# Two attention layers followed by a routed four-expert feed-forward with layer norms

A Trainium2 kernel in raw Bass, and a series of changes to it. Each change is traced through the code, then its result is given.

The kernel runs a sixteen-head attention over 2048 tokens, a second sixteen-head attention with small heads, and a feed-forward in which each token uses one of four experts. The tensor body issues all matmuls and transposes. Most results pass through three PSUM banks named `ring`, which keys take in the order of the list `USES`: a key's place gives its bank by `USE[key] % RING` and its count on `full` and `free` by `USE[key] // RING + 1`. The scalar body does exponentials, copies and the experts' Relu, the vector body does maxima, biases, statistics and expert sums, Pool does splits, the experts' masked bias rows and norms in SBUF, and the sync body moves data. All ordering between engines comes from semaphores, and results that an engine reads back itself are ordered by `link`, by a wait on a counter it has raised, or by way of another engine that has waited for them.

## The inputs

The reference program's inputs, by name, type and shape:

~~~text
L0_attn_x: float32 [1, 2048, 128]
L0_attn_W_qkv: float32 [128, 3072]
L0_attn_b_qkv: float32 [3072]
L0_attn_W_out: float32 [1024, 128]
L0_attn_b_out: float32 [128]
L0_ffn_Wq: float32 [128, 128]
L0_ffn_bq: float32 [128]
L0_ffn_Wk: float32 [128, 128]
L0_ffn_bk: float32 [128]
L0_ffn_Wv: float32 [128, 128]
L0_ffn_bv: float32 [128]
L0_ffn_Wo: float32 [128, 128]
L0_ffn_bo: float32 [128]
L0_ffn_router_w: float32 [128, 1]
L0_ffn_router_b: float32 [1]
L0_ffn_W1: float32 [4, 128, 512]
L0_ffn_b1: float32 [4, 512]
L0_ffn_W2: float32 [4, 512, 128]
L0_ffn_b2: float32 [4, 128]
L0_ffn_ln1_g: float32 [128]
L0_ffn_ln1_b: float32 [128]
L0_ffn_ln2_g: float32 [128]
L0_ffn_ln2_b: float32 [128]
~~~

## The kernel

This version passes the check below. Parts that the changes do not touch are left out, as marked.

~~~python
from contextlib import ExitStack
import numpy as np
import concourse.bass as bass
from concourse import mybir
F32 = mybir.dt.float32
F32R = mybir.dt.float32r
I32 = mybir.dt.int32
ACT = mybir.ActivationFunctionType
ALU = mybir.AluOpType
AX = mybir.AxisListType
S = 2048
DM = 128
NT = S // 128
CW = 512
NC = S // CW
QT = CW // 128
EPS = 1e-5
H1, D1 = 16, 64
PAIRS = H1 // 2
CHUNKS1 = PAIRS * NC
LAST1 = CHUNKS1 - 1
STEPS1 = NT // 2
SCALE1 = D1 ** -0.5
SLOTS1 = 8
POOL_ADDS = 11
DVE_ADDS = 4
LAST_POOL_ADDS = 7
LAST_DVE_ADDS = 7
H2, D2 = 16, 8
GROUPS = H2 // 4
# ... lines 31 to 33 left out
VW = 16
MROW = 3 * D2
E, FF = 4, 512
FT = FF // 128
# ... lines 38 to 40 left out
RING = 3
COUPLES = [(q, kc) for kc in range(NC) for q in range(QT)]
# ... lines 43 to 57 left out
def recip_quarters(k, j):
    if k < LAST1:
        return [j - 2] if 2 <= j < 2 + QT else []
    return {2: [0, 1], 3: [2, 3]}.get(j, [])
# ... lines 62 to 82 left out
def start1():
    tiles = [[("couple", 0, q, kc) for q in range(QT)] for kc in range(NC)]
    early = [("couple", 1, *c) for c in COUPLES[:EARLY1]]
    return ([("T", c) for c in range(NC)] + [("Q", 0), ("K", 0, 0), ("V", 0, 0), ("V", 0, 1), ("K", 0, 1)] + tiles[0]
            + [("K", 0, 2)] + tiles[1] + [("K", 0, 3), ("V", 0, 2), ("V", 0, 3)] + tiles[2] + [("Q", 1)] + tiles[3]
            + [("rows",)] + early[:3] + [("fin", 0)] + early[3:])
def uses1():
    uses = []
    def use(it):
        if it[0] == "couple":
            uses.extend([("max", *it[1:], h) for h in range(2)])
        else:
            uses.append(it)
# ... lines 96 to 111 left out
SPLIT_BY_DVE = [("K2", 0, 3)]
EARLY2 = STEPS2 - MAX2_STEPS
def tiles2(n, t):
    to = n + 1 if t < MAX2_STEPS else n + 2
    q, kc = divmod((t + EARLY2) % STEPS2, NC)
    if to >= BLOCKS2:
        return [], []
    return [(to, h, q, kc) for h in (2, 3)], [(to, h, q, kc) for h in (0, 1)]
def experts(c):
    items = [("h", c, 0, f) for f in range(FT)]
    for e in range(E):
        for q in range(QT):
            items.append(("yo", c, e, q))
            if e + 1 < E:
                items.append(("h", c, e + 1, q))
    return items
FF_STEPS = (2, 4, 5, 6, 7, 8, 9, 10, 11, 13, 14)
def items2(n, t):
    c, g = divmod(n, GROUPS)
    items = []
    if n < 2:
        if n == 0 and t in (3, 6):
            items.append(("V2", {3: 2, 6: 3}[t]))
        if t in (5, 7, 8, 9):
            items.append(("K2", n + 2, (5, 7, 8, 9).index(t)))
    if t == 1 and n > 0:
        items.append(("o", n - 1))
    if t == 4 and n + 2 < BLOCKS2:
        items.append(("Q2", n + 2))
    if t == MAX2_STEPS and n + 1 < BLOCKS2:
        items.append(("fin2", n + 1))
    if c > 0:
        if g == 0:
            items += {5: [("ot", c - 1)], 7: [("wo", c - 1)], 14: [("xt", c - 1)], 15: [("rk", c - 1)]}.get(t, [])
        elif t in FF_STEPS:
            k = FF_STEPS.index(t) + len(FF_STEPS) * (g - 1)
            items += experts(c - 1)[k:k + 1]
    return items
def start2():
    def tiles(kc):
        return [("max2", 0, h, q, kc) for q in range(QT) for h in (2, 3, 0, 1)]
    early = [("max2", 1, h, 0, kc) for kc in range(NC) for h in (2, 3, 0, 1)]
    return ([("sums", LAST1)] + tiles(2)[:6] + [("y", LAST1)] + tiles(2)[6:] + [("T2", 3), ("K2", 0, 3)] + early[:4]
            + tiles(3) + early[4:8] + [("fin2", 0), ("K2", 1, 3)] + early[8:])
def end2():
    c = NC - 1
    return [("o", BLOCKS2 - 1), ("ot", c), ("wo", c), ("xt", c), ("rk", c)] + experts(c)
def uses2():
    uses = start2()
    for n in range(BLOCKS2):
        for t in range(STEPS2):
            for couple in tiles2(n, t):
                uses += [("max2", *x) for x in couple]
            uses += items2(n, t)
    return uses + end2()
USES = uses1() + uses2()
USE = {key: n for n, key in enumerate(USES)}
assert len(USE) == len(USES)
assert all(("h", c, e, f) in USE and ("yo", c, e, f) in USE for c in range(NC) for e in range(E) for f in range(FT))
def build(nc, x, w_pairs, wout_pairs, bqk_pairs, bv_pairs, b_out, pos, wqk_groups, wv2, bqk_groups, bv2,
          parts, w_o, b_o, router_w, router_b, w1, b1, w2, b2, ln1_g, ln1_b, ln2_g, ln2_b, identity, out):
    ctx = ExitStack()
    with ctx:
        def sb(name, shape, dt=F32):
            return ctx.enter_context(nc.sbuf_tensor(name, shape, dt))
        def sem(name):
            return ctx.enter_context(nc.semaphore(name))
# ... lines 179 to 221 left out
        stats = sb("stats", [128, NT, 6])
        credit = stats[:].rearrange("p t n -> p (t n)")
        mv = sb("mv", [128, NT, 2])
        std = sb("std", [128, NT])
        rstd = sb("rstd", [128, NT])
        prob_flat = prob[:].rearrange("p s h n -> p (s h n)")
        prob2 = prob_flat[:, 0:4096].rearrange("p (a r k n) -> p a r k n", a=2, r=2, k=2)
        hid = prob_flat[:, 4096:8192].rearrange("p (a f n) -> p a f n", a=2, f=FT)
        w2_sb = sb("w2_sb", [128, E, FT, 128])
        ff = sb("ff", [128, 2, QT, DM])
        own_row = sb("own_row", [128, QT, DM])
        xn_tok = prob_flat[:, 0:2048].rearrange("p (t n) -> p t n", t=NT)
        ot = sb("ot", [128, 2, CW])
        tail_rows = sb("tail_rows", [128, 5 + E, DM])
        b1_sb = sb("b1_sb", [128, E * FT])
        rb_sb = sb("rb_sb", [128, 1])
        wo_sb = sb("wo_sb", [128, DM])
        rw_sb = sb("rw_sb", [128, 1])
        keys = sb("keys", [128, 4, NT])
        keys_i = sb("keys_i", [128, NT], I32)
        mask = sb("mask", [128, E, NT])
        sc = [ctx.enter_context(nc.psum_tensor(f"scores{h}", [128, 2, CW], F32)) for h in range(2)]
        acc_o = ctx.enter_context(nc.psum_tensor("acc_o", [128, CW], F32))
        ring = [ctx.enter_context(nc.psum_tensor(f"ring{n}", [128, CW], F32)) for n in range(RING)]
# ... lines 246 to 251 left out
        sc_ready = [sem(f"sc_ready{u}") for u in range(2)]
        exp_done, pv_done, o_copied = sem("exp_done"), sem("pv_done"), sem("o_copied")
        pool_acc, dve_acc = sem("pool_acc"), sem("dve_acc")
        rec_ready, onorm_ready, row_ready = sem("rec_ready"), sem("onorm_ready"), sem("row_ready")
        mx_ready, m_dma = sem("mx_ready"), sem("m_dma")
        qh_ready, kh_ready, kl_ready = sem("qh_ready"), sem("kh_ready"), sem("kl_ready")
        blank = sem("blank")
        ld2, w1_ld, ld3 = sem("ld2"), sem("w1_ld"), sem("ld3")
        stats2, rstd_ready, s_ready, x1b_ready, s_row = sem("stats2"), sem("rstd_ready"), sem("s_ready"), sem("x1b_ready"), sem("s_row")
        v2_ones, q2_ready, rounded_ready = sem("v2_ones"), sem("q2_ready"), sem("rounded_ready")
        k2_ready = [sem(f"k2_ready{g}") for g in range(GROUPS)]
        sc2_ready = [sem(f"sc2_ready{u}") for u in range(2)]
        exp2_done = [sem(f"exp2_done{u}") for u in range(2)]
        pv2_done, o2_copied, rs2_ready = sem("pv2_done"), sem("o2_copied"), sem("rs2_ready")
        mx2_ready, m2_dma = sem("mx2_ready"), sem("m2_dma")
        pool_own = sem("pool_own")
        stats3, stats4, rstd3, rstd4 = sem("stats3"), sem("stats4"), sem("rstd3"), sem("rstd4")
        x_ready, mask_ready, ff_ready = sem("x_ready"), sem("mask_ready"), sem("ff_ready")
        out_ready, out_dma = sem("out_ready"), [sem(f"out_dma{a}") for a in range(2)]
        def bank_of(key):
            return USE[key] % RING
        def nth(key):
            return USE[key] // RING + 1
        def wait_full(engine, key):
            engine.wait_ge(full[bank_of(key)], nth(key))
        def wait_free(engine, key):
            engine.wait_ge(free[bank_of(key)], nth(key))
        def pool_adds(T):
            return POOL_ADDS * (T // NT) + max(T % NT, 1)
        def dve_adds(T):
            return DVE_ADDS * (T // NT) + T % NT - POOL_ADDS
        block = ctx.enter_context(nc.Block())
        @block.tensor
        def _(pe):
            def begin(key):
                n = USE[key]
                if n >= RING:
                    pe.wait_ge(free[n % RING], n // RING)
                return ring[n % RING]
            def end(last, key):
                last.then_inc(full[bank_of(key)], 1)
            def half(h):
                return slice(64 * h, 64 * h + 64)
            def tokens1(c):
                bank = begin(("T", c))
                for q in range(QT):
                    last = nc.tensor.transpose(bank[:, q * 128:(q + 1) * 128], xn_tok[:, c * QT + q, :], ident[:])
                end(last, ("T", c))
            def q_proj(k):
                p, c = k // NC, k % NC
                bank = begin(("Q", k))
                end(nc.tensor.matmul(bank[:], w_all[:, p, 0:128], xnt[:, c * CW:(c + 1) * CW], start=True, stop=True),
                    ("Q", k))
            def k_proj(p, b):
                bank = begin(("K", p, b))
                end(nc.tensor.matmul(bank[:], w_all[:, p, 128:256], xnt[:, b * CW:(b + 1) * CW], start=True, stop=True),
                    ("K", p, b))
# ... lines 309 to 315 left out
            def rows1():
                bank = begin(("rows",))
                for p in range(PAIRS):
                    last = nc.tensor.matmul(bank[:, 0:DM], bv_all[:, p:p + 1].to_broadcast([128, 128]), wout_sb[:, p, :],
                                            start=(p == 0), stop=(p == PAIRS - 1))
                end(last, ("rows",))
            def rows2():
                pe.wait_ge(ld2, 16 * LOADS2)
                pe.wait_ge(ld3, 16 * LOADS3)
                bank = begin(("rows2",))
                end(nc.tensor.matmul(bank[:, 0:DM], bv2_sb[:, 0:1].to_broadcast([128, 128]), wo_sb[:], start=True, stop=True),
                    ("rows2",))
            def couple(k, q, kc):
                p, c = k // NC, k % NC
                pe.wait_ge(qh_ready, k + 1)
                pe.wait_ge(kh_ready, NC * p + kc + 1)
                for h in range(2):
                    bank = begin(("max", k, q, kc, h))
# ... lines 334 to 336 left out
            def fin(k):
                pe.wait_ge(mx_ready, k + 1)
                bank = begin(("fin", k))
                end(nc.tensor.transpose(bank[0:8, 0:128], mx[:, 0:8], ident[:]), ("fin", k))
# ... lines 341 to 370 left out
            def sums(k):
                pe.wait_ge(dve_acc, DVE_ADDS * (k + 1) if k < LAST1 else DVE_ADDS * k + LAST_DVE_ADDS)
                bank = begin(("sums", k))
                if k == LAST1:
# ... lines 375 to 380 left out
            def y(k):
                bank = begin(("y", k))
                for q in range(QT):
                    pe.wait_ge(onorm_ready, k + 1 if k < LAST1 else k + 1 + q)
                    last = nc.tensor.matmul(bank[:, q * 128:(q + 1) * 128], onorm[:, q * 128:(q + 1) * 128],
                                            wout_sb[:, k // NC, :], start=True, stop=True)
# ... lines 387 to 407 left out
            def quarter(h):
                return slice(32 * h, 32 * h + 32)
            def tokens2(c):
                pe.wait_ge(s_ready, c + 1)
                bank = begin(("T2", c))
                for q in range(QT):
                    last = nc.tensor.transpose(bank[:, q * 128:(q + 1) * 128], s_sb[:, c * QT + q, :], ident[:])
                end(last, ("T2", c))
            def q2_proj(n):
                c, g = divmod(n, GROUPS)
                wait_free(pe, ("T2", c))
                bank = begin(("Q2", n))
                end(nc.tensor.matmul(bank[:], wqk_sb[:, g, 0:128], xnt[:, c * CW:(c + 1) * CW], start=True, stop=True), ("Q2", n))
            def k2_proj(g, b):
                wait_free(pe, ("T2", b))
                bank = begin(("K2", g, b))
                end(nc.tensor.matmul(bank[:], wqk_sb[:, g, 128:256], xnt[:, b * CW:(b + 1) * CW], start=True, stop=True),
                    ("K2", g, b))
            def v2_proj(b):
                wait_free(pe, ("T2", b))
                bank = begin(("V2", b))
                for q in range(QT):
                    t = b * QT + q
                    last = nc.tensor.matmul(bank[:, q * 128:(q + 1) * 128], xnt[:, t * 128:(t + 1) * 128], wv2_sb[:],
                                            start=True, stop=True)
                end(last, ("V2", b))
            def max2(n, h, q, kc):
                pe.wait_ge(q2_ready, n + 1)
                pe.wait_ge(k2_ready[n % GROUPS], kc + 1)
                bank = begin(("max2", n, h, q, kc))
                end(nc.tensor.matmul(bank[:], q_all[quarter(h), n % 4, q * 128:(q + 1) * 128],
                                     k_all[quarter(h), KEYS2[n % GROUPS], kc * CW:(kc + 1) * CW], start=True, stop=True),
                    ("max2", n, h, q, kc))
            def fin2(n):
                pe.wait_ge(mx2_ready, n + 1)
                bank = begin(("fin2", n))
                end(nc.tensor.transpose(bank[0:16, 0:128], mx[:, 0:16], ident[:]), ("fin2", n))
            def scores2(T, u):
                n, t = divmod(T, STEPS2)
                if T > 0:
                    pe.wait_ge(exp2_done[u], T)
                if t == 0:
                    pe.wait_ge(m2_dma, 64 * (n + 1))
                    pe.wait_ge(k2_ready[n % GROUPS], NC)
                for i in range(2):
                    h = 2 * u + i
                    nc.tensor.matmul(sc[u][:, i, :], k_all[quarter(h), KEYS2[n % GROUPS], t * 128:(t + 1) * 128],
                                     q_all[quarter(h), n % 4, :], start=True, stop=True).then_inc(sc2_ready[u], 1)
            def values2(T):
                n, t = divmod(T, STEPS2)
                if n == 0 and t % QT == 0:
                    wait_free(pe, ("V2", t // QT))
                if t == 0:
                    if n > 0:
                        pe.wait_ge(o2_copied, n)
                    else:
                        pe.wait_ge(v2_ones, 2)
                for u in range(2):
                    pe.wait_ge(exp2_done[u], T + 1)
                    for i in range(2):
                        h = 2 * u + i
                        last = nc.tensor.matmul(acc_o[32 * h:32 * h + VW, :], v2[:, t, 4 * (n % GROUPS) + h, :],
                                                prob2[:, u, T % 2, i, :], start=(t == 0), stop=(t == NT - 1))
                last.then_inc(pv2_done, 1)
            def o_rows(n):
                pe.wait_ge(o2_copied, n + 1)
                bank = begin(("o", n))
                for q in range(QT):
                    last = nc.tensor.transpose(bank[:, q * 128:(q + 1) * 128], oraw[:, n % 2, q * 128:(q + 1) * 128], ident[:])
                end(last, ("o", n))
            def o_turn(c):
                wait_free(pe, ("o", GROUPS * c + GROUPS - 1))
                bank = begin(("ot", c))
                for q in range(QT):
                    last = nc.tensor.transpose(bank[:, q * 128:(q + 1) * 128], o2[:, c * QT + q, :], ident[:])
                end(last, ("ot", c))
            def o_proj(c):
                wait_free(pe, ("ot", c))
                bank = begin(("wo", c))
                for q in range(QT):
# ... lines 488 to 496 left out
            def router(c):
                wait_free(pe, ("xt", c))
                bank = begin(("rk", c))
                for q in range(QT):
# ... lines 501 to 503 left out
            def hidden(c, e, f):
                wait_free(pe, ("xt", c))
                pe.wait_ge(w1_ld, 16)
                bank = begin(("h", c, e, f))
                end(nc.tensor.matmul(bank[:], w1_sb[:, e, f * 128:(f + 1) * 128], xnt[:, c * CW:(c + 1) * CW],
                                     start=True, stop=True), ("h", c, e, f))
            def expert_out(c, e, q):
                for f in range(FT):
                    wait_free(pe, ("h", c, e, f))
                bank = begin(("yo", c, e, q))
                for f in range(FT):
                    last = nc.tensor.matmul(bank[:, 0:DM], hid[:, e % 2, f, q * 128:(q + 1) * 128], w2_sb[:, e, f, :],
                                            start=(f == 0), stop=(f == FT - 1))
                end(last, ("yo", c, e, q))
# ... lines 518 to 564 left out
            for k in range(CHUNKS1):
                for j in range(STEPS1):
                    for n in range(2):
                        T = NT * k + 2 * (j + 1) + n
# ... lines 569 to 587 left out
            for n in range(BLOCKS2):
                for t in range(STEPS2):
                    T = STEPS2 * n + t
# ... lines 591 to 601 left out
        def _(act):
            def deviation(n):
                act.wait_ge(var_ready, n)
                nc.scalar.activation(std[:], std[:], ACT.Sqrt).then_inc(std_ready, 1)
            def v_copy(p, b):
                wait_full(act, ("V", p, b))
                nc.scalar.activation(v1[:, p % 2, b * QT:(b + 1) * QT, :], ring[bank_of(("V", p, b))][:]
                                     .rearrange("p (t n) -> p t n", t=QT), ACT.Copy).then_inc(free[bank_of(("V", p, b))], 1)
            def sums_copy(k):
                wait_full(act, ("sums", k))
                if k > 0:
                    act.wait_ge(rec_ready, QT * k)
                nc.scalar.activation(ssum[:], ring[bank_of(("sums", k))][:], ACT.Copy).then_inc(free[bank_of(("sums", k))], 1)
# ... lines 615 to 624 left out
            def copy_o1(k):
                act.wait_ge(pv_done, STEPS1 * (k + 1))
                if k > 0:
                    act.wait_ge(onorm_ready, k)
                nc.scalar.activation(oraw[:, 0, :], acc_o[:], ACT.Copy).then_inc(o_copied, 1)
            def exps2(T, u):
                act.wait_ge(sc2_ready[u], 2 * (T + 1))
                if T >= 2:
                    act.wait_ge(pv2_done, T - 1)
                nc.scalar.activation(prob2[:, u, T % 2, :, :], sc[u][:, :, :], ACT.Exp, scale=SCALE2).then_inc(exp2_done[u], 1)
            def copy_o2(n):
                act.wait_ge(pv2_done, STEPS2 * (n + 1))
                if n >= 2:
                    wait_full(act, ("o", n - 2))
                nc.scalar.activation(oraw[:, n % 2, :], acc_o[:], ACT.Copy).then_inc(o2_copied, 1)
            def copy_side(key, to, bank):
                wait_full(act, key)
                nc.scalar.activation(to, bank, ACT.Copy).then_inc(free[bank_of(key)], 1)
            def item2(it):
                kind = it[0]
# ... lines 645 to 654 left out
                elif kind == "h":
                    c, e, f = it[1:]
                    wait_full(act, it)
                    if E * c + e >= 2:
                        wait_full(act, ("yo", *divmod(E * c + e - 2, E), QT - 1))
                    nc.scalar.activation(hid[:, e % 2, f, :], bank[:], ACT.Relu,
                                         bias=b1_sb[:, e * FT + f:e * FT + f + 1]).then_inc(free[bank_of(it)], 1)
# ... lines 662 to 667 left out
            for k in range(CHUNKS1):
                for j in range(STEPS1):
                    for n in range(2):
                        T = NT * k + 2 * (j + 1) + n
# ... lines 672 to 686 left out
            for n in range(BLOCKS2):
                for t in range(STEPS2):
                    T = STEPS2 * n + t + 1
# ... lines 690 to 698 left out
        def _(pool):
            def split_keys(p, b):
                n = NC * p + b
                wait_free(pool, ("K", p, b))
                cols = slice(b * CW, (b + 1) * CW)
                nc.gpsimd.tensor_tensor(khi[:, p % 2, cols], kf[:], zero[:].to_broadcast([128, CW]), ALU.subtract).then_inc(kh_ready, 1)
                pool.wait_ge(kh_ready, n + 1)
                nc.gpsimd.tensor_tensor(klo[:, p % 2, cols], kf[:], khi[:, p % 2, cols].bitcast(F32),
                                        ALU.subtract).then_inc(kl_ready, 1)
            def add(T):
                k, t = T // NT, T % NT
                pool.wait_ge(exp_done, T + 1)
                if t == 1:
                    if k >= 2:
                        wait_full(pool, ("sums", k - 2))
                    nc.gpsimd.tensor_tensor(accp[:, k % 2], prob[:, (T - 1) % SLOTS1], prob[:, T % SLOTS1], ALU.add).then_inc(pool_acc, 1)
                else:
                    pool.wait_ge(pool_acc, pool_adds(T) - 1)
                    nc.gpsimd.tensor_tensor(accp[:, k % 2], accp[:, k % 2], prob[:, T % SLOTS1], ALU.add).then_inc(pool_acc, 1)
            def normalise(k):
                pool.wait_ge(o_copied, k + 1)
                pool.wait_ge(rec_ready, QT * (k + 1))
                if k > 0:
                    wait_full(pool, ("y", k - 1))
                nc.gpsimd.tensor_tensor(onorm[:], oraw[:, 0, :], rec[:], ALU.mult).then_inc(onorm_ready, 1)
            own = [0]
            def link(ins):
                own[0] += 1
                ins.then_inc(pool_own, 1)
                pool.wait_ge(pool_own, own[0])
            def tokens_of(tensor, c):
                return tensor[:, c * QT:(c + 1) * QT, :]
            def all_tokens(row):
                return tail_rows[:, row:row + 1, :].to_broadcast([128, QT, DM])
            def deviations(stage, c, measured, ready):
                v = lnv[:, NC * stage + c]
                pool.wait_ge(measured, c + 1)
                link(nc.gpsimd.tensor_scalar(v[:, 0, :], mv[:, c * QT:(c + 1) * QT, 1], EPS, None, ALU.add))
                link(nc.gpsimd.tensor_tensor(v[:, 1, :], v[:, 0, :], halves[:], ALU.pow))
                link(nc.gpsimd.tensor_tensor(v[:, 2, :], v[:, 1, :], v[:, 1, :], ALU.mult))
                link(nc.gpsimd.tensor_tensor(v[:, 2, :], v[:, 2, :], v[:, 0, :], ALU.mult))
                link(nc.gpsimd.tensor_scalar(v[:, 3, :], v[:, 2, :], -0.5, 1.5, ALU.mult, ALU.add))
                nc.gpsimd.tensor_tensor(v[:, 4, :], v[:, 1, :], v[:, 3, :], ALU.mult).then_inc(ready, 1)
            def split2(key, to, part, n, ready):
                wait_free(pool, key)
                if n > 0:
                    pool.wait_ge(rounded_ready, n)
                nc.gpsimd.tensor_scalar(rounded[:], kf[:], parts_sb[:, part:part + 1], None, ALU.mult).then_inc(rounded_ready, 1)
                pool.wait_ge(rounded_ready, n + 1)
                nc.gpsimd.tensor_tensor(to, kf[:], rounded[:].bitcast(F32), ALU.subtract).then_inc(ready, 1)
            order2 = [it for it in USES if it[0] in ("K2", "Q2") and it not in SPLIT_BY_DVE]
            def split_of(it):
                n = order2.index(it)
                if it[0] == "K2":
                    g, b = it[1:]
                    split2(it, k_all[:, KEYS2[g], b * CW:(b + 1) * CW], 1, n, k2_ready[g])
                else:
                    split2(it, q_all[:, it[1] % 4, :], 0, n, q2_ready)
            def rows_added(c):
                wait_full(pool, ("T2", c))
                wait_free(pool, ("rows2",))
                nc.gpsimd.tensor_tensor(tokens_of(s_sb, c), tokens_of(s_sb, c), all_tokens(0), ALU.add).then_inc(s_row, 1)
                nc.gpsimd.tensor_tensor(tokens_of(x1, c), tokens_of(x1, c), all_tokens(4), ALU.add).then_inc(x1b_ready, 1)
            def normalised3(c):
                deviations(1, c, stats3, rstd3)
                pool.wait_ge(rstd3, c + 1)
                v = lnv[:, NC + c]
                for q in range(QT):
# ... lines 767 to 770 left out
                link(nc.gpsimd.tensor_tensor(tokens_of(s_sb, c), tokens_of(s_sb, c), all_tokens(1), ALU.mult))
                nc.gpsimd.tensor_tensor(tokens_of(s_sb, c), tokens_of(s_sb, c), all_tokens(2), ALU.add).then_inc(x_ready, 1)
            def expert_rows(c):
                pool.wait_ge(mask_ready, c + 1)
                if c >= 2:
                    pool.wait_ge(out_dma[c % 2], 16 * (c // 2))
                for e in range(E):
                    for q in range(QT):
                        t = c * QT + q
                        last = nc.gpsimd.tensor_scalar(own_row[:, q, :], tail_rows[:, 5 + e, :], mask[:, e, t:t + 1], None, ALU.mult)
                    link(last)
                    last = nc.gpsimd.tensor_tensor(ff[:, c % 2], ff[:, c % 2] if e else tokens_of(s_sb, c), own_row[:], ALU.add)
                    if e < E - 1:
                        link(last)
                last.then_inc(ff_ready, 1)
            def normalised4(c):
                deviations(2, c, stats4, rstd4)
                pool.wait_ge(rstd4, c + 1)
                v = lnv[:, 2 * NC + c]
                for q in range(QT):
                    t = c * QT + q
                    last = nc.gpsimd.tensor_scalar(ff[:, c % 2, q, :], ff[:, c % 2, q, :], mv[:, t, 0:1], v[:, 4, q:q + 1],
                                                   ALU.subtract, ALU.mult)
                link(last)
                link(nc.gpsimd.tensor_tensor(ff[:, c % 2], ff[:, c % 2], all_tokens(3), ALU.mult))
                nc.gpsimd.tensor_tensor(ff[:, c % 2], ff[:, c % 2], tokens_of(x1, c), ALU.add).then_inc(out_ready, 1)
            nc.gpsimd.memset(mrow[:].rearrange("p a n -> p (a n)").bitcast(F32), 0.0).then_inc(blank, 1)
            nc.gpsimd.memset(onesw[:].bitcast(F32), 0.0).then_inc(blank, 1)
            pool.wait_ge(blank, 2)
            for h in range(2):
                nc.gpsimd.memset(onesw[64 * h:64 * h + 1, :].bitcast(F32), 1.0).then_inc(blank, 1)
                pool.wait_ge(blank, 3 + h)
            for b in range(NC):
                split_keys(0, b)
            def late(k, j):
                for it in LATE1.get((k, j), []):
                    if it[0] in ("K2", "Q2"):
                        split_of(it)
            for k in range(CHUNKS1):
                if k == CHUNKS1 - 2:
                    pool.wait_ge(pv_done, STEPS1 * (CHUNKS1 - NC))
                    nc.gpsimd.memset(v2[:, 0:NT // 2, :, D2:D2 + 1].rearrange("p t h n -> p (t h) n"), 1.0).then_inc(v2_ones, 1)
                for t in range(1, (POOL_ADDS if k < LAST1 else LAST_POOL_ADDS) + 1):
                    add(NT * k + t)
# ... lines 815 to 821 left out
                        split_keys(*last_item1(k, 3)[1:])
                    if t == 10 and k == CHUNKS1 - 2:
                        late(k, 4)
                if last_item1(k, 6) and last_item1(k, 6)[0] == "K":
                    split_keys(*last_item1(k, 6)[1:])
                if k == CHUNKS1 - 2:
                    late(k, 5)
                    late(k, 6)
            late(LAST1, 4)
            deviations(0, 2, stats2, rstd_ready)
            late(LAST1, 5)
            late(LAST1, 7)
            pool.wait_ge(pv_done, STEPS1 * CHUNKS1)
            nc.gpsimd.memset(v2[:, NT // 2:NT, :, D2:D2 + 1].rearrange("p t h n -> p (t h) n"), 1.0).then_inc(v2_ones, 1)
            deviations(0, 3, stats2, rstd_ready)
            for it in start2():
                if it[0] == "K2" and it not in SPLIT_BY_DVE:
                    split_of(it)
            for c in range(NC):
                rows_added(c)
# ... lines 842 to 858 left out
        def _(sp):
# ... lines 860 to 864 left out
            sp.dma_start(pos_sb[:], pos).then_inc(ld, 16)
            sp.dma_start(row_sb[:], b_out[None, :].to_broadcast([128, DM])).then_inc(ld, 16)
            sp.dma_start(wout_sb[:], wout_pairs.rearrange("a k n -> k a n")).then_inc(pairs_dma, 16)
            sp.dma_start(bv_all[:], bv_pairs).then_inc(pairs_dma, 16)
# ... lines 869 to 877 left out
            for n, src in enumerate((b_o, ln1_g, ln1_b, ln2_g, ln2_b)):
                sp.dma_start(tail_rows[:, n, :], src[None, :].to_broadcast([128, DM])).then_inc(ld3, 16)
            for e in range(E):
                sp.dma_start(tail_rows[:, 5 + e, :], b2[e:e + 1, :].to_broadcast([128, DM])).then_inc(ld3, 16)
                sp.dma_start(w2_sb[:, e], w2[e].rearrange("(f k) n -> k f n", k=128)).then_inc(ld3, 16)
            sp.dma_start(rb_sb[:], router_b[None, :].to_broadcast([128, 1])).then_inc(ld3, 16)
            for k in range(CHUNKS1):
                wait_free(sp, ("fin", k))
# ... lines 886 to 892 left out
            def store(c):
                sp.wait_ge(out_ready, c + 1)
                sp.dma_start(out_t[:, c * QT:(c + 1) * QT, :], ff[:, c % 2]).then_inc(out_dma[c % 2], 16)
            for n in range(BLOCKS2):
                wait_free(sp, ("fin2", n))
# ... lines 898 to 904 left out
            for a in range(2):
                sp.wait_ge(out_dma[a], 16 * NC // 2)
        @block.vector
        def _(dve):
            own = [0]
            def link(ins):
                own[0] += 1
                ins.then_inc(dve_own, 1)
                dve.wait_ge(dve_own, own[0])
            def statistics(src):
# ... lines 915 to 919 left out
                link(last)
            def norm(n, dst, src, affine=None):
                statistics(src)
                nc.vector.tensor_scalar(std[:], mv[:, :, 1], EPS, None, ALU.add).then_inc(var_ready, 1)
                dve.wait_ge(std_ready, n)
                link(nc.vector.reciprocal(rstd[:], std[:]))
# ... lines 926 to 933 left out
            def all_tokens(row):
                return tail_rows[:, row:row + 1, :].to_broadcast([128, NT, DM])
            def open_(key):
                wait_full(dve, key)
                return ring[bank_of(key)]
            def done(last, key):
                last.then_inc(free[bank_of(key)], 1)
            def tokens1(c):
                bank = open_(("T", c))
                done(nc.vector.tensor_copy(xnt[:, c * CW:(c + 1) * CW], bank[:]), ("T", c))
# ... lines 944 to 951 left out
            def k_proj(p, b):
# ... lines 953 to 956 left out
                done(nc.vector.scalar_tensor_tensor(kf[:], bank[:], bqk_all[:, p, 1:2], pos_sb[:, b * CW:(b + 1) * CW],
                                                    ALU.add, ALU.add), ("K", p, b))
            def couple(k, q, kc):
                for h in range(2):
                    bank = open_(("max", k, q, kc, h))
                    done(nc.vector.reduce_max(mxp1[k % 2][:, h * QT + q, kc:kc + 1], bank[:], AX.X), ("max", k, q, kc, h))
            def mred(k):
                q, kc = COUPLES[-1]
                for h in range(2):
                    wait_free(dve, ("max", k, q, kc, h))
                if k > 0:
                    wait_free(dve, ("fin", k - 1))
                nc.vector.reduce_max(mx[:, 0:8], mxp1[k % 2], AX.X).then_inc(mx_ready, 1)
            def fin(k):
                if k > 0:
                    dve.wait_ge(m_dma, 32 * k)
                bank = open_(("fin", k))
                done(nc.vector.tensor_scalar(m_rows[0:8, :], bank[0:8, 0:128], -1.0, None, ALU.mult), ("fin", k))
            def rows2():
                bank = open_(("rows2",))
                done(nc.vector.tensor_tensor(tail_rows[:, 0, :], tail_rows[:, 0, :], bank[:, 0:DM], ALU.add), ("rows2",))
            def rows1():
# ... lines 979 to 981 left out
                nc.vector.tensor_tensor(x1[:], x1[:], row_sb[:].rearrange("p (a n) -> p a n", a=1)
                                        .to_broadcast([128, NT, DM]), ALU.add).then_inc(row_ready, 1)
            def add(T):
                k = T // NT
# ... lines 986 to 1031 left out
            def tile_stats(c, src):
                for q in range(QT):
                    last = nc.vector.bn_stats(stats[:, c * QT + q, :], src[:, q, :])
                link(last)
                for q in range(QT):
                    last = nc.vector.bn_aggr(mv[:, c * QT + q, :], stats[:, c * QT + q, :])
                return last
            def chunk_of(tensor, c):
                return tensor[:, c * QT:(c + 1) * QT, :]
            def all_tokens2(row):
                return tail_rows[:, row:row + 1, :].to_broadcast([128, QT, DM])
# ... lines 1043 to 1046 left out
                    last = nc.vector.tensor_scalar(s_sb[:, t, :], x1[:, t, :], mv[:, t, 0:1], lnv[:, c, 4, q:q + 1],
                                                   ALU.subtract, ALU.mult)
                last.then_inc(s_ready, 1)
            def tokens2(c):
                bank = open_(("T2", c))
                done(nc.vector.tensor_copy(xnt[:, c * CW:(c + 1) * CW], bank[:]), ("T2", c))
            def plus_bias(key, bias):
                n = order2.index(key)
                bank = open_(key)
                if n > 0:
                    before = order2[n - 1]
                    if before[0] == "K2":
                        dve.wait_ge(k2_ready[before[1]], before[2] + 1)
                    else:
                        dve.wait_ge(q2_ready, before[1] + 1)
                done(nc.vector.tensor_scalar(kf[:], bank[:], bias, None, ALU.add), key)
                if key in SPLIT_BY_DVE:
                    g, b = key[1:]
                    wait_free(dve, key)
                    link(nc.vector.tensor_scalar(rounded[:], kf[:], parts_sb[:, 1:2], None, ALU.mult))
                    nc.vector.tensor_tensor(k_all[:, KEYS2[g], b * CW:(b + 1) * CW], kf[:], rounded[:].bitcast(F32),
                                            ALU.subtract).then_inc(k2_ready[g], 1)
            order2 = [it for it in USES if it[0] in ("K2", "Q2")]
            def max2(n, h, q, kc):
                key = ("max2", n, h, q, kc)
                bank = open_(key)
                done(nc.vector.reduce_max(mxp2[n % 2][:, h * QT + q, kc:kc + 1], bank[:], AX.X), key)
            def mred2(n):
                for x in ([("max2", *x) for couple2 in tiles2(n - 1, MAX2_STEPS - 1) for x in couple2] if n > 0 else
                          [("max2", 0, h, QT - 1, NC - 1) for h in (0, 1)]):
                    wait_free(dve, x)
                if n > 0:
                    wait_free(dve, ("fin2", n - 1))
# ... lines 1080 to 1098 left out
            def o_proj(c):
                dve.wait_ge(s_row, c + 1)
                bank = open_(("wo", c))
                done(nc.vector.tensor_tensor(chunk_of(s_sb, c), chunk_of(s_sb, c), bank[:].rearrange("p (t n) -> p t n", t=QT),
                                             ALU.add), ("wo", c))
                wait_free(dve, ("wo", c))
                tile_stats(c, chunk_of(s_sb, c)).then_inc(stats3, 1)
            def floor(dst, src, tmp, c):
                ints = keys_i[:, c * QT:(c + 1) * QT]
# ... lines 1108 to 1111 left out
            def router(c):
                key, whole, quarter, tmp = (keys[:, r, c * QT:(c + 1) * QT] for r in range(4))
                bank = open_(("rk", c))
                done(nc.vector.tensor_scalar(key, bank[:, 0:QT], rb_sb[:, 0:1], None, ALU.add), ("rk", c))
                wait_free(dve, ("rk", c))
                floor(whole, key, tmp, c)
                link(nc.vector.tensor_scalar(key, whole, 1.0 / E, None, ALU.mult))
                floor(quarter, key, tmp, c)
                link(nc.vector.scalar_tensor_tensor(key, quarter, -float(E), whole, ALU.mult, ALU.add))
                for e in range(E):
                    last = nc.vector.tensor_scalar(mask[:, e, c * QT:(c + 1) * QT], key, float(e), None, ALU.is_equal)
                last.then_inc(mask_ready, 1)
            def expert_out(c, e, q):
                t = c * QT + q
                bank = open_(("yo", c, e, q))
                if e == 0:
                    dve.wait_ge(ff_ready, c + 1)
                else:
                    wait_free(dve, ("yo", c, e - 1, q))
                done(nc.vector.scalar_tensor_tensor(ff[:, c % 2, q, :], bank[:, 0:DM], mask[:, e, t:t + 1], ff[:, c % 2, q, :],
                                                    ALU.mult, ALU.add), ("yo", c, e, q))
                if (e, q) == (E - 1, QT - 1):
                    for n in range(QT):
                        wait_free(dve, ("yo", c, e, n))
                    tile_stats(c, ff[:, c % 2]).then_inc(stats4, 1)
            def normalised3(c):
                dve.wait_ge(rstd3, c + 1)
                for q in range(QT):
                    t = c * QT + q
                    last = nc.vector.tensor_scalar(s_sb[:, t, :], s_sb[:, t, :], mv[:, t, 0:1], lnv[:, NC + c, 4, q:q + 1],
                                                   ALU.subtract, ALU.mult)
                link(last)
                link(nc.vector.tensor_tensor(chunk_of(s_sb, c), chunk_of(s_sb, c), all_tokens2(1), ALU.mult))
                nc.vector.tensor_tensor(chunk_of(s_sb, c), chunk_of(s_sb, c), all_tokens2(2), ALU.add).then_inc(x_ready, 1)
            def normalised4(c):
                dve.wait_ge(out_ready, c)
                dve.wait_ge(rstd4, c + 1)
                dve.wait_ge(x1b_ready, NC)
                for q in range(QT):
                    t = c * QT + q
                    last = nc.vector.tensor_scalar(ff[:, c % 2, q, :], ff[:, c % 2, q, :], mv[:, t, 0:1],
                                                   lnv[:, 2 * NC + c, 4, q:q + 1], ALU.subtract, ALU.mult)
                link(last)
                link(nc.vector.tensor_tensor(ff[:, c % 2], ff[:, c % 2], all_tokens2(3), ALU.mult))
                nc.vector.tensor_tensor(ff[:, c % 2], ff[:, c % 2], chunk_of(x1, c), ALU.add).then_inc(out_ready, 1)
            def item2(it):
                kind = it[0]
# ... lines 1159 to 1180 left out
            def stats_of(c):
                wait_free(dve, ("y", CHUNKS1 - NC + c))
                tile_stats(c, chunk_of(x1, c)).then_inc(stats2, 1)
            def add_apart(T):
                dve.wait_ge(exp_done, T + 1)
                if T % NT == LAST_POOL_ADDS + 2:
                    wait_full(dve, ("sums", LAST1 - 1))
                    nc.vector.tensor_tensor(accp[:, 1 - LAST1 % 2], prob[:, (T - 1) % SLOTS1], prob[:, T % SLOTS1], ALU.add).then_inc(dve_acc, 1)
                else:
                    dve.wait_ge(dve_acc, DVE_ADDS * LAST1 + T % NT - LAST_POOL_ADDS - 2)
                    nc.vector.tensor_tensor(accp[:, 1 - LAST1 % 2], accp[:, 1 - LAST1 % 2], prob[:, T % SLOTS1], ALU.add).then_inc(dve_acc, 1)
            for k in range(CHUNKS1):
                for j in range(STEPS1):
# ... lines 1194 to 1226 left out
            dve.wait_ge(o_copied, CHUNKS1)
            dve.wait_ge(onorm_ready, LAST1)
            wait_full(dve, ("y", LAST1 - 1))
            bank = open_(("sums", LAST1))
            for q in range(QT):
                cols = slice(q * 128, (q + 1) * 128)
                last = nc.vector.reciprocal(rec[:, cols], bank[:, cols])
                if q == QT - 1:
                    done(last, ("sums", LAST1))
                    wait_free(dve, ("sums", LAST1))
                else:
                    link(last)
# ... lines 1239 to 1261 left out
def positions():
# ... lines 1263 to 1268 left out
    return np.ascontiguousarray(np.tile(pe.T, (2, 1)))
def rounded_rows():
    out = np.zeros((128, 2), np.float32)
    for h in range(4):
        out[32 * h + 2 * D2:32 * h + 3 * D2, 0] = 1
        out[32 * h + D2:32 * h + 2 * D2, 1] = 1
    return out
def kernel(**inputs):
# ... lines 1277 to 1307 left out
    handles = {k: nc.dram_tensor(k, v.shape, mybir.dt.from_np(v.dtype), kind="ExternalInput").ap() for k, v in arrays.items()}
    out = nc.dram_tensor("out", [S, DM], F32, kind="ExternalOutput").ap()
# ... lines 1310 to 1313 left out
~~~

## The check

Each version is built for the chip and then run in the instruction-level simulator with its race detector on. The run must end, and the outputs must be finite and agree with the reference within bounds. A version can fail by a data race (a PSUM bank conflict among them), a semaphore race, a deadlock, NaN or inf, wrong values, a read of memory that it has not written, or a refusal by the build. The simulator fills memory that was never written with NaN and refuses most reads of bytes that still belong to an earlier tile.

## Change 1, to the kernel above

~~~diff
--- before.py
+++ after.py
@@ -155,7 +155,7 @@
             + tiles(3) + early[4:8] + [("fin2", 0), ("K2", 1, 3)] + early[8:])
 def end2():
     c = NC - 1
-    return [("o", BLOCKS2 - 1), ("ot", c), ("wo", c), ("xt", c), ("rk", c)] + experts(c)
+    return [("o", BLOCKS2 - 1), ("ot", c), ("wo", c), ("xt", c)] + experts(c)[:1] + [("rk", c)] + experts(c)[1:]
 def uses2():
     uses = start2()
     for n in range(BLOCKS2):
~~~

In end2(), the change moves ("rk", c) behind the first item of experts(c), so that ("h", c, 0, 0) takes its ring bank ahead of the router's. Two things are to be checked: whether the tensor, scalar and vector bodies all serve these keys in the order from which USE counts full and free, and whether the hid half that ("h", c, 0, 0) fills has been read by its earlier "yo" matmuls.

Write n for the place of `("xt", c)` in `USES`. `("h", c, 0, 0)` now stands at n + 1 and `("rk", c)` at n + 2, and `bank_of` and `nth` follow these places. With `RING = 3` the first takes the bank of `("ot", c)` and the second that of `("wo", c)`. ACT frees the "h" keys and DVE frees "rk", so neither body's own sequence changes, and as the two keys hold different banks, the order in which PE issues them alters no bank's counts. `("h", c, 0, 3)`, at n + 5, reuses the router's bank, which `router` on DVE frees with its first instruction after waiting only for that bank to be full. No circle closes.

For c = 3 and e = 0, `E * c + e - 2` is 10 and `divmod(10, 4)` is (2, 2), so ACT waits until `("yo", 2, 2, 3)` is full. Half 0 of `hid` was last read by the "yo" matmuls of that expert. The Trainium skill, "TensorE: Matmul & The Clock Gate", states that matmuls complete in program order, so the wait covers all of them. The 32 items of `experts(2)` fit the 33 slots of blocks 13 to 15, ahead of `end2()`.

Verdict: it passes the check.

Result: the version passed the check.

## Change 2, on top of change 1

~~~diff
--- before.py
+++ after.py
@@ -267,6 +267,7 @@
         pool_own = sem("pool_own")
         stats3, stats4, rstd3, rstd4 = sem("stats3"), sem("stats4"), sem("rstd3"), sem("rstd4")
         x_ready, mask_ready, ff_ready = sem("x_ready"), sem("mask_ready"), sem("ff_ready")
+        own_added = sem("own_added")
         out_ready, out_dma = sem("out_ready"), [sem(f"out_dma{a}") for a in range(2)]
         def bank_of(key):
             return USE[key] % RING
@@ -1124,13 +1125,19 @@
             def expert_out(c, e, q):
                 t = c * QT + q
                 bank = open_(("yo", c, e, q))
-                if e == 0:
+                to, before = ff[:, c % 2, q, :], ff[:, c % 2, q, :]
+                if e > 0:
+                    wait_free(dve, ("yo", c, e - 1, q))
+                elif c < NC - 1:
                     dve.wait_ge(ff_ready, c + 1)
                 else:
-                    wait_free(dve, ("yo", c, e - 1, q))
-                done(nc.vector.scalar_tensor_tensor(ff[:, c % 2, q, :], bank[:, 0:DM], mask[:, e, t:t + 1], ff[:, c % 2, q, :],
-                                                    ALU.mult, ALU.add), ("yo", c, e, q))
-                if (e, q) == (E - 1, QT - 1):
+                    dve.wait_ge(out_dma[c % 2], 16 * (c // 2))
+                    before = s_sb[:, t, :]
+                if (c, e, q) == (NC - 1, E - 1, 0):
+                    dve.wait_ge(own_added, 1)
+                done(nc.vector.scalar_tensor_tensor(to, bank[:, 0:DM], mask[:, e, t:t + 1], before, ALU.mult, ALU.add),
+                     ("yo", c, e, q))
+                if c < NC - 1 and (e, q) == (E - 1, QT - 1):
                     for n in range(QT):
                         wait_free(dve, ("yo", c, e, n))
                     tile_stats(c, ff[:, c % 2]).then_inc(stats4, 1)
~~~

For the last chunk, the change makes expert_out start from s_sb instead of waiting for ff_ready, wait for own_added at the last expert, and leave out tile_stats. Two things are to be checked: whether some instruction raises own_added to 1 before that wait must pass, and whether every other access to ff[:, c % 2] in the last chunk, expert_rows included, is ordered with these writes.

`own_added = sem("own_added")` makes a new counter, and the only other line naming it is `dve.wait_ge(own_added, 1)`. No `then_inc` raises it, so DVE would stop at `("yo", 3, 3, 0)`.

`expert_out` used to wait for `ff_ready` >= 4 in chunk 3, and only `expert_rows` raises it, so Pool calls that for c = 3 and writes `ff[:, 1]`. DVE now first writes the same bytes after waiting only for its ring bank to be full and for `out_dma[1]` >= 16: the writers are unordered.

A third fault is met first. `router(3)` writes `mask[:, 0, 12:16]` after its last `link`; only `mask_ready` follows, which Pool awaits, and the `ff_ready` wait carried that back to DVE. Now `("yo", 3, 0, 0)` reads `mask[:, 0, 12:13]` with no wait covering the write. The Trainium skill, "VectorE: DVE Perf Modes", says such a same-engine read needs a semaphore. It also says one intervening instruction removed the stale read, and three mask writes stand here, so by that measurement this read would not be stale on a chip. The detector refuses this read, ahead of the same instruction's `ff` write and the `own_added` wait.

Verdict: it fails with a data race.

Result: the version failed with a data race.

~~~text
RaceCondition: Single-core race (core 0)
READ(mask) without proper synchronization with prior op WRITE(mask) which is DVE instruction #2883, but this READ is only synchronized with DVE instructions through #2882.
Prior Instruction I-31140 : DVE TensorScalarPtr wait:S[dve_own]>=63 out=[dt.float32@mask_set+12:[[64, 128], [1, 4]]] in=[dt.float32@keys_set+12:[[64, 128], [1, 4]], 0] op0=AluOpType.is_equal reverse0=False op1=AluOpType.bypass reverse1=False apply_transpose=False is_tensor_scalar_addr=False is_scalar_tensor_tensor=False is_tensor_tensor_scan=False negate_second_output=False 
[cut]
~~~

## Change 3, to the kernel above

~~~diff
--- before.py
+++ after.py
@@ -121,9 +121,9 @@
     items = [("h", c, 0, f) for f in range(FT)]
     for e in range(E):
         for q in range(QT):
-            items.append(("yo", c, e, q))
             if e + 1 < E:
                 items.append(("h", c, e + 1, q))
+            items.append(("yo", c, e, q))
     return items
 FF_STEPS = (2, 4, 5, 6, 7, 8, 9, 10, 11, 13, 14)
 def items2(n, t):
@@ -267,6 +267,7 @@
         pool_own = sem("pool_own")
         stats3, stats4, rstd3, rstd4 = sem("stats3"), sem("stats4"), sem("rstd3"), sem("rstd4")
         x_ready, mask_ready, ff_ready = sem("x_ready"), sem("mask_ready"), sem("ff_ready")
+        own_added = sem("own_added")
         out_ready, out_dma = sem("out_ready"), [sem(f"out_dma{a}") for a in range(2)]
         def bank_of(key):
             return USE[key] % RING
~~~

The change makes experts() list ("h", c, e + 1, q) before ("yo", c, e, q) and allocates a semaphore own_added. Two things are to be checked: whether the hid half that ("h", c, e + 1, q) overwrites has been read by every ("yo", c, e - 1, q) matmul, and whether PE, ACT and DVE can serve the new order over the RING banks without waiting on each other in a cycle.

`expert_out` on PE reads `hid[:, e % 2, f, ...]`, so the half that `("h", c, e + 1, q)` fills was last read by the four matmul groups of expert e - 1, or of expert 3 of the chunk before when e is 0. ACT's index `E * c + e - 2`, taken for expert e + 1, names that expert with `QT - 1`. In the new list `("yo", c, 0, 3)` is item 11 and `("h", c, 2, 0)` item 12, so the awaited key still comes first. The Trainium skill, "TensorE: Matmul & The Clock Gate", states that matmuls complete in program order, so the last group's count covers the other three.

`("h", c, e, 3)` is item 8e + 2 for e of 1 to 3, and `("yo", c, e, 0)` comes at 8e + 5, or at 28 for e = 3, behind it. `begin` waits three places back in `USES`, DVE waits for expert e - 1, and `ff_ready` hangs on `mask_ready` from "rk", listed before all experts. Every such wait points backward, the list keeps 32 items in the same slots, and no wait names `own_added`.

Verdict: it passes the check.

Result: the version passed the check.
